# A change to a kernel

A Trainium2 kernel in raw Bass. Each change is traced through the code before it is run; then its result is given, and at the end why.

## The inputs

The reference program's inputs, by name, type and shape:

~~~text
L0_attn_x: float32 [2, 1024, 128]
L0_attn_ln_w: float32 [128]
L0_attn_ln_b: float32 [128]
L0_attn_qkv_w: float32 [384, 128]
L0_attn_qkv_b: float32 [384]
L0_attn_out_w: float32 [128, 128]
L0_attn_out_b: float32 [128]
L0_ffn_w_gate: float32 [352, 128]
L0_ffn_w_up: float32 [352, 128]
L0_ffn_w_down: float32 [128, 352]
L1_attn_gamma: float32 [1, 1, 128]
L1_attn_beta: float32 [1, 1, 128]
L1_attn_w_qkv: float32 [128, 384]
L1_attn_w_out: float32 [128, 128]
L1_attn_b_out: float32 [128]
L1_ffn_router_w: float32 [160, 128]
L1_ffn_expert_bias: float32 [160]
L1_ffn_w_gate: float32 [160, 64, 128]
L1_ffn_w_down: float32 [160, 128, 64]
L1_ffn_w_gate_shared: float32 [64, 128]
L1_ffn_w_down_shared: float32 [128, 64]
~~~

## The kernel

This version passes the check below. Parts that the changes do not touch are left out, as marked.

~~~python
import concourse.bass as bass
from concourse import mybir
from contextlib import ExitStack
F32 = mybir.dt.float32
F32R = mybir.dt.float32r
F16 = mybir.dt.float16
BF16 = mybir.dt.bfloat16
I32 = mybir.dt.int32
ALU = mybir.AluOpType
ACT = mybir.ActivationFunctionType
AX = mybir.AxisListType
P = 128
# ... lines 13 to 16 left out
):
    B, N, D = x.shape
    T = B * N
    NT = T // P
    NB = N // P
    GT = 4
    NG = NT // GT
    CH = 512
    NC = T // CH
    CB = N // CH
    RING = 6
    H0, HD0 = 16, 8
    HG = 4
    NHG = H0 // HG
    NBH = B * NHG
# ... lines 32 to 37 stand in the diff
    TIE_DOWN = 1.0 - 2.0 ** -22
    H1, HD1 = 4, 32
    SCALE1 = float(HD1) ** -0.5
    NE, INTER, _ = e_gate.shape
    NP = NE // 2
    ROUTED_SCALE = 2.5
    HALF = T // 2
    NE2 = NE - P
    EPS = 1e-5
    assert D == P and T % CH == 0 and P < NE <= 2 * P and 2 * INTER == P and HD1 * H1 == P
    es = ExitStack()
    with es:
        def sb(name, shape, dt, stack=es):
            return stack.enter_context(nc.sbuf_tensor(name, shape, dt))
        def sem(name):
            return es.enter_context(nc.semaphore(name))
        PS = es.enter_context(nc.psum_tensor("PS", [P, 8, 512], F32))
        def bank(k):
            return PS[:, k, :]
        ident = sb("ident", [P, P], F32)
        ident16 = sb("ident16", [P, P], F16)
        identr = sb("identr", [P, P], F32R)
        X = sb("X", [P, NT, D], F32)
        XN = sb("XN", [P, NT, D], F32)
        Hn = sb("Hn", [P, NT, D], F32)
        HT = sb("HT", [P, T], F32)
        stats = sb("stats", [P, NT, 6], F32)
        mv = sb("mv", [P, NT, 2], F32)
        ve = sb("ve", [P, 2, NT], F32)
        sd = sb("sd", [P, 2, NT], F32)
        ir = sb("ir", [P, 2, NT], F32)
        nt = sb("nt", [P, 2, NT], F32)
        cols = sb("cols", [P, 4], F32)
        qkvb = sb("qkvb", [P, 3 * D], F32)
        outb = sb("outb", [P, D], F32)
        outb1 = sb("outb1", [P, D], F32)
        ebias = sb("ebias", [P, NE], F32)
        qkvbr = sb("qkvbr", [P, 2, 3 * D], F32R)
        ebiasr = sb("ebiasr", [P, 2, NE], F32R)
        w1 = sb("w1", [P, 3 * D], F32)
        wo1 = sb("wo1", [P, D], F32)
        rt_raw = sb("rt_raw", [80, 2, D], F32)
        shg_raw = sb("shg_raw", [INTER, D], F32)
# ... lines 81 to 86 left out
        ph0 = ExitStack()
        qkvT = sb("qkvT", [P, 3 * D], F32, ph0)
        ss = sb("ss", [P, NG, GT * 32], F32, ph0)
        rt = sb("rt", [P, NG, GT * 32], F32, ph0)
        rn = sb("rn", [P, 2, GT * 32], F32, ph0)
        rw = sb("rw", [P, GT * 32], F32, ph0)
        V = sb("V", [P, NBH, NB, HG * HD0], F32, ph0)
        QT = sb("QT", [P, NHG, N], F16, ph0)
        KT = sb("KT", [P, NHG, N], F16, ph0)
        VS = sb("VS", [P, 2, NB, HG, 32], F32, ph0)
        rden = sb("rden", [P, 2, GT * HG], F32, ph0)
        guT = sb("guT", [P, 2, I0], F32, ph0)
        qy = sb("qy", [P, GT * I0], F32, ph0)
        qe = sb("qe", [P, GT * I0], F32, ph0)
        qs = sb("qs", [P, 128], F32, ph0)
        qi = sb("qi", [P, 128], F32, ph0)
        K4 = sb("K4", [P, 2, GT, H0, 4, HD0], F16, ph0)
        gu_raw = sb("gu_raw", [FP, 2 * FA, D], F32, ph0)
        dn_raw = sb("dn_raw", [P, I0], F32, ph0)
        Gs = sb("Gs", [P, 2, I0], F32, ph0)
        TH = sb("TH", [P, 2, I0], F32, ph0)
        pre = ExitStack()
        qkvw_raw = sb("qkvw_raw", [P, 3, D], F32, pre)
        outw_raw = sb("outw_raw", [P, D], F32, pre)
        QK0 = sb("QK0", [P, GT * 32, HD0], F32, pre)
        pre.close()
        E = sb("E", [P, RING, 3, CH], F32, ph0)
# ... lines 114 to 128 stand in the diff
        XQ, XQT = Hn, HT
        SQ = [a[:, 0:GT * 32 * HD0].rearrange("p (h d) -> p h d", d=HD0) for a in (qy, qe)]
        ph1 = ExitStack()
        XH = sb("XH", [P, T], F32R, ph1)
# ... lines 133 to 139 stand in the diff
        krec = sb("krec", [P, B], F32, ph1)
        hmask = sb("hmask", [P, P], F32, ph1)
        ctxs = sb("ctxs", [P, B, P], F32, ph1)
        mix = sb("mix", [P, B, P], F32, ph1)
        pr = sb("pr", [P, 2, 2, NE], F32, ph1)
        top = sb("top", [P, 2, 8], F32, ph1)
        rest = sb("rest", [P, 2, NE], F32, ph1)
        tsum = sb("tsum", [P, 2, 2], F32, ph1)
        cw = sb("cw", [P, 2, 2, NE], F32, ph1)
        CWT = sb("CWT", [P, 2, T], F32, ph1)
        CWB = sb("CWB", [P, 2, 2, HALF], F32, ph1)
        SHS = sb("SHS", [P, 2, CH], F32, ph1)
        wg_raw = sb("wg_raw", [P, 2, P], F32, ph1)
        wd_raw = sb("wd_raw", [P, 2, P], F32, ph1)
        wgH = sb("wgH", [P, 2, P], F32R, ph1)
        wgL = sb("wgL", [P, 2, P], F32R, ph1)
        wdH = sb("wdH", [P, 2, P], F32R, ph1)
        wdL = sb("wdL", [P, 2, P], F32R, ph1)
        SI = sb("SI", [P, 2, CH], F32, ph1)
        HM = sb("HM", [P, 4, CH], F32, ph1)
        HH = sb("HH", [P, 4, CH], F32R, ph1)
        HLo = sb("HLo", [P, 4, CH], F32R, ph1)
        MT = sb("MT", [P, T], F32, ph1)
        ph1.close()
        names = (
            "ident_dve bh_act bl_dve ld_x0 ld_x1 ld_x2 ld_x3 ld_attn ld_out ld_ffn ld_l1 consts "
            "wT_pe wT_act var_dve sd_act r1_dve xn_pool h_dve hT_pe hT_act qkv_pe qkv_act ss_dve rt_act k4_dve "
            "qkT_pe qkT_act qkT_dve fw_dve xq_dve shade_pe shade_dve th_act hq_dve "
# ... lines 168 to 174 stand in the diff
        S = {n: sem(n) for n in names}
        ld_x = [S[f"ld_x{g}"] for g in range(NG)]
        cw_dram = nc.dram_tensor("combine_weights", [NE, T], F32).ap()
        block = es.enter_context(nc.Block())
        x_t = x.rearrange("b n d -> (b n) d").rearrange("(t p) d -> p t d", p=P)
        out_t = out.rearrange("b n d -> (b n) d").rearrange("(t p) d -> p t d", p=P)
# ... lines 181 to 190 left out
        def load_combine(eng, j, q, half):
            c = slice(HALF * half, HALF * half + HALF)
            for e in range(2):
                row = cw_dram[bass.ds(j * 2 + e, 1), c]
                eng.dma_start(CWB[INTER * e:INTER * e + INTER, q, half, :], row.broadcast_to([INTER, HALF]))\
# ... lines 196 to 199 left out
        STEPS = 2 * NC
# ... lines 201 to 206 left out
        GRP = NHG * CB
        STEPS0 = GRP * NB
        STEPS1 = B * STEPS0
# ... lines 210 to 223 left out
        SHADE = [SHADE_AT[g] for g in sorted(SHADE_AT)] + [("o", B * GRP - 1)]
        TANH_AT = {g + 1: w[1] for g, w in SHADE_AT.items() if w[0] == "g"}
        @block.sync
        def _(sp):
            def load_x(g):
                sp.dma_start(X[:, GT * g:GT * g + GT, :], x_t[:, GT * g:GT * g + GT, :]).then_inc(ld_x[g], 16)
# ... lines 230 to 239 left out
            for n, a in enumerate((w_gate, w_up)):
                sp.dma_start(gu_raw[:, FA * n:FA * n + FA, :], a.rearrange("(a p) h -> p a h", p=FP))\
                  .then_inc(S["ld_ffn"], 16)
            sp.dma_start(dn_raw[:, :], w_down).then_inc(S["ld_ffn"], 16)
            for n, a in enumerate((gamma, beta)):
                sp.dma_start(cols[:, 2 + n:3 + n], a.rearrange("a b d -> d (a b)")).then_inc(S["ld_l1"], 16)
            sp.dma_start(outb1[:, :], b_out1.partition_broadcast(P)).then_inc(S["ld_l1"], 16)
            sp.dma_start(ebias[:, :], expert_bias.partition_broadcast(P)).then_inc(S["ld_l1"], 16)
            sp.dma_start(w1[:, :], w_qkv1).then_inc(S["ld_l1"], 16)
# ... lines 249 to 252 left out
            sp.wait_ge(S["x1_dve"], NT)
# ... lines 254 to 256 left out
            def store_combine(half):
                c = slice(HALF * half, HALF * half + HALF)
                sp.wait_ge(S["ct_act"], NT // 4 * (half + 1))
# ... lines 260 to 271 left out
            def loads_ahead(i, last):
                for q in range(2):
                    j = i * 2 + (2 + q)
                    sp.wait_ge(S["m_dve"], i * STEPS + (NC * q + NC // 2))
# ... lines 276 to 280 left out
                    sp.wait_ge(S["m_dve"], i * STEPS + (NC * q + NC))
                    load_combine(sp, j, q, 1)
            with sp.Fori(0, NP // 2 - 2) as i:
                loads_ahead(i, False)
            loads_ahead(NP // 2 - 2, True)
            for g in range(NG):
                sp.wait_ge(S["fo_dve"], g + 1)
                sp.dma_start(out_t[:, GT * g:GT * g + GT, :], X[:, GT * g:GT * g + GT, :]).then_inc(S["stored"], 16)
            sp.wait_ge(S["stored"], 16 * NG)
        @block.gpsimd
        def _(pool):
            nc.gpsimd.memset(ident[:, :], 0.0)
            pool.drain()
            nc.gpsimd.affine_select(out=ident[:, :], in_=ident[:, :], compare_op=ALU.not_equal, fill=1.0,
# ... lines 295 to 308 left out
            for g in range(NG):
                pool.wait_ge(S["r1_dve"], g // CB + 1)
                for t in range(GT * g, GT * g + GT):
                    last = nc.gpsimd.tensor_scalar(XN[:, t, :], X[:, t, :], mv[:, t, 0:1], ir[:, 0, t:t + 1],
                                                   ALU.subtract, ALU.mult)
                last.then_inc(S["xn_pool"], 1)
            pool.wait_ge(S["qkv_act"], NT)
            for n in range(2, NBH):
                pool.wait_ge(S["av_pe"], CB * NB * (n - 1))
                stage_v(n, n % 2)
            pool.wait_ge(S["x1_dve"], NT)
            nc.gpsimd.memset(hmask[:, :], 0.0)
            nc.gpsimd.memset(SHS[:, :, :], 0.0)
            pool.drain()
            for h in range(H1):
                r = slice(HD1 * h, HD1 * h + HD1)
                last = nc.gpsimd.memset(hmask[r, r], 1.0)
# ... lines 326 to 336 stand in the diff
                return nc.scalar.activation(dst, src, ACT.Copy)
            def roots(n, tiles):
                act.wait_ge(S["var_dve"], n)
                gs = slice(tiles[0], tiles[-1] + 1)
                nc.scalar.activation(sd[:, :, gs], ve[:, :, gs], ACT.Sqrt).then_inc(S["sd_act"], 1)
            def h_T(g):
                act.wait_ge(S["hT_pe"], g + 1)
                nc.scalar.activation(HT[:, CH * g:CH * g + CH], bank(2 + g % 2), ACT.Identity,
                                     bias=cols[:, 1:2], scale=cols[:, 0:1]).then_inc(S["hT_act"], 1)
            def heads(g, tiles=range(GT)):
                for j in tiles:
                    t = GT * g + j
                    act.wait_ge(S["qkv_pe"], t + 1)
                    src = bank(4 + t % 2)
                    qk = src[:, 0:2 * D].rearrange("p (h d) -> p h d", d=HD0)
                    copy(QK[g][:, 32 * j:32 * j + 32, :], qk)
                    nc.scalar.activation(SQ[g % 2][:, 32 * j:32 * j + 32, :], qk, ACT.Square)
                    copy(V[:, NHG * (t // NB):NHG * (t // NB) + NHG, t % NB, :], src[:, 2 * D:3 * D].rearrange("p (n w) -> p n w", n=NHG))\
# ... lines 355 to 357 left out
            copy(qkvT[:, :], bank(0)[:, 0:3 * D]).then_inc(S["wT_act"], 1)
            act.wait_ge(S["ld_attn"], 64)
            copy(qkvbr[:, 0, :], qkvb[:, :]).then_inc(S["bh_act"], 1)
            h_T(0)
            h_T(1)
            roots(2, range(NB, NT))
# ... lines 364 to 366 left out
            def head_T(t):
                k = t % NB
                act.wait_ge(S["qkT_pe"], t + 1)
                src = bank(6 + t % 2).bitcast(F16).rearrange("p (w n t) -> p w n t", w=2, n=NHG)
                copy(KT[:, :, P * k:P * k + P], src[:, 1, :, :])
                copy(QT[:, :, P * k:P * k + P], src[:, 0, :, :]).then_inc(S["qkT_act"], 1)
# ... lines 373 to 379 left out
            def half_tanh(t):
                act.wait_ge(S["shade_dve"], SHADE.index(("g", t)) + 1)
# ... lines 382 to 387 left out
            copy(outT[:, :], bank(1)[:, 0:D])
            copy(rT[:, :], bank(0)[:, 0:NE])
            copy(shgT[:, :], bank(0)[:, NE:NE + INTER])
            act.wait_ge(S["shd_zero"], 1)
            copy(shdT[0:INTER, :], bank(0)[0:INTER, 256:256 + P]).then_inc(S["w2T_act"], 1)
# ... lines 393 to 405 left out
            def x_T(g):
                act.wait_ge(S["xT_pe"], g + 1)
                copy(XH[:, CH * g:CH * g + CH], bank(2)).then_inc(S["xH_act"], 1)
                act.wait_ge(S["h1_pe"], g + 1)
                nc.scalar.activation(HT[:, CH * g:CH * g + CH], bank(3), ACT.Identity,
# ... lines 411 to 417 left out
            copy(rTr[:, 0, :], rT[:, :])
            copy(shgTr[:, 0, :], shgT[:, :])
            copy(ebiasr[:, 0, :], ebias[:, :]).then_inc(S["bh_act"], 1)
            act.wait_ge(S["ld_l1"], 16 * 9)
            for t in range(NT):
# ... lines 423 to 430 stand in the diff
                    x_T(t // GT - 2)
            x_T(NG - 2)
            roots(B + NG, range(NT - GT, NT))
            def by_expert(r):
                act.wait_ge(S["ct_pe"], r + 1)
# ... lines 436 to 444 stand in the diff
            def exp_k(b):
                act.wait_ge(S["km_dve"], b + 1)
                nc.scalar.activation(EK[:, b, :], PS[:, 0:CB, :], ACT.Exp,
                                     bias=kmax[:, b:b + 1], accum_out=ksum[:, b:b + 1]).then_inc(S["ek_act"], 1)
            def exp_T(g, k):
                act.wait_ge(S["ekT_pe"], g + 1)
                copy(EKt[:, GT * g:GT * g + GT, :], bank(k).rearrange("p (t n) -> p t n", t=GT))\
                    .then_inc(S["ekT_act"], 1)
            def shared(c):
                act.wait_ge(S["sh_pe"], max(2 * c, 1))
# ... lines 455 to 470 stand in the diff
            v1(3, 2)
            by_expert(1)
            probabilities(4)
            exp_T(0, 6)
            exp_T(1, 2)
# ... lines 476 to 489 left out
            def w_high(n, what, q, at_bank):
                act.wait_ge(S["wg_pe"], n)
                for dst, at in what:
                    last = copy(dst[:, q[at], :], bank(6 + at_bank)[:, P * at:P * at + P])
# ... lines 494 to 497 left out
            def high(slot, count):
                act.wait_ge(S["m_dve"], count + 1)
                copy(HH[:, slot % 4, :], HM[:, slot % 4, :]).then_inc(S["hi_act"], 1)
# ... lines 501 to 508 left out
            def expert_steps(i, last):
                for s in range(STEPS):
# ... lines 511 to 514 left out
                    q = s // NC
                    if s % NC == 0 and not (last and q == 1):
                        what = ((wdH, 1),) if last else ((wgH, 0), (wdH, 1))
                        w_high(i * 2 + (3 + q), what, (q, 1 - q), q)
            with act.Fori(0, NP // 2 - 1) as i:
                expert_steps(i, False)
            expert_steps(NP // 2 - 1, True)
            for c in range(NC):
                act.wait_ge(S["d_pe"], NC * (NP - 1) + c + 1)
                copy(MT[:, CH * c:CH * c + CH], bank(c)).then_inc(S["mt_act"], 1)
        @block.vector
        def _(dve):
            TT, TS, STT = nc.vector.tensor_tensor, nc.vector.tensor_scalar, nc.vector.scalar_tensor_tensor
            def norm_stats(tiles):
                gs = slice(tiles[0], tiles[-1] + 1)
                for t in tiles:
                    if t % GT == 0:
                        dve.wait_ge(ld_x[t // GT], 16)
                    nc.vector.bn_stats(stats[:, t, :], X[:, t, :])
# ... lines 534 to 538 left out
                TS(ve[:, 1, gs], mv[:, gs, 1], 1.0 + EPS, EPS * EPS, ALU.mult, ALU.add).then_inc(S["var_dve"], 1)
# ... lines 540 to 556 left out
            def quantise(dst, src, parts, blocks):
# ... lines 558 to 580 left out
                return TT(dst, y, s.unsqueeze(2).broadcast_to(wide), ALU.mult)
            dve.wait_ge(S["consts"], 1)
            nc.vector.tensor_copy(ident16[:, :], ident[:, :])
            nc.vector.tensor_copy(identr[:, :], ident[:, :]).then_inc(S["ident_dve"], 1)
            for b in range(B):
                norm_stats(range(NB * b, NB * b + NB))
                norm_roots(b + 1, range(NB * b, NB * b + NB))
                for t in range(NB * b, NB * b + NB):
# ... lines 589 to 591 left out
                    if t % GT == GT - 1:
                        last.then_inc(S["h_dve"], 1)
# ... lines 594 to 596 left out
            def square_sums(g):
                dve.wait_ge(S["qkv_act"], GT * (g + 1))
                nc.vector.tensor_reduce(ss[:, g, :], SQ[g % 2], AX.X, ALU.add)
                dve.drain()
                nc.vector.tensor_scalar_max(ss[:, g, :], ss[:, g, :], 1e-24).then_inc(S["ss_dve"], 1)
            def split_heads(g):
# ... lines 603 to 605 left out
                TT(qk, qk, rn[:, g % 2, :].unsqueeze(2).broadcast_to([P, GT * 32, HD0]), ALU.mult)
# ... lines 607 to 612 left out
            def head_rows(t):
                g, j = t // GT, t % GT
                src = HL[:, g % 2, j, 0, :, :, :].rearrange("p h s d -> p h (s d)")
                nc.vector.tensor_copy(Q4[:, g % 2, j, :, :, :].rearrange("p h (u s) d -> p h u (s d)", u=2),
                                      src.unsqueeze(2).broadcast_to([P, H0, 2, 2 * HD0]))
                for part in range(2):
                    src = HL[:, g % 2, j, 1, :, part, :].unsqueeze(2).broadcast_to([P, H0, 2, HD0])
                    last = nc.vector.tensor_copy(K4[:, g % 2, j, :, 2 * part:2 * part + 2, :], src)
                last.then_inc(S["k4_dve"], 1)
            def head_T(t):
                k = t % NB
                dve.wait_ge(S["qkT_pe"], t + 1)
                src = bank(6 + t % 2).bitcast(F16).rearrange("p (w n t) -> p w n t", w=2, n=NHG)
                nc.vector.tensor_copy(KT[:, :, P * k:P * k + P], src[:, 1, :, :])
                nc.vector.tensor_copy(QT[:, :, P * k:P * k + P], src[:, 0, :, :]).then_inc(S["qkT_dve"], 1)
            def filled(kind, n):
                dve.wait_ge(S["shade_pe"], SHADE.index((kind, n)) + 1)
                return bank(7)
            def divide(m):
                b, n, c = m // GRP, m // CB % NHG, m % CB
                src = filled("o", m).rearrange("p (t c w) -> p (t c) w", t=GT, c=HG)
                nc.vector.reciprocal(rden[:, m % 2, :], src[:, :, HD0])
                dve.drain()
                dst = AO[:, b, GT * c:GT * c + GT, n, :].rearrange("p t (c d) -> p t c d", c=HG)
                src = src.rearrange("p (t c) w -> p t c w", c=HG)
                rd = rden[:, m % 2, :].rearrange("p (t c) -> p t c", c=HG)
                TT(dst, src[:, :, :, 0:HD0], rd.unsqueeze(3).broadcast_to([P, GT, HG, HD0]),
                   ALU.mult).then_inc(S["shade_dve"], 1)
            def output(m):
                dve.wait_ge(S["av_pe"], NB * (m + 1))
                nc.vector.tensor_copy(OS[:, m % 2, :], bank(6)).then_inc(S["oc_dve"], 1)
            def second_keys(n):
                nc.vector.tensor_copy(KT[:, n, :], filled("k", n).bitcast(F16)).then_inc(S["shade_dve"], 1)
            def second_queries(n):
                nc.vector.tensor_copy(QT[:, n, :], filled("q", n).bitcast(F16)).then_inc(S["shade_dve"], 1)
# ... lines 648 to 655 stand in the diff
                nc.vector.tensor_copy(Gs[:, t % 2, :], filled("g", t)[:, 0:I0]).then_inc(S["shade_dve"], 1)
            def hidden(t):
                dve.wait_ge(S["th_act"], t + 1)
                STT(Gs[:, t % 2, :], TH[:, t % 2, :], 1.0, Gs[:, t % 2, :], ALU.add, ALU.mult)
                dve.drain()
                STT(HF[:, t, :], Gs[:, t % 2, :], 0.5, filled("u", t)[:, 0:I0], ALU.mult, ALU.mult)\
                    .then_inc(S["shade_dve"], 1)
            def quantise_down():
                dve.wait_ge(S["ld_ffn"], 48)
                dn = dn_raw[:, :].rearrange("p (b k) -> p b k", k=BLK)
                quantise(dn, dn, P, I0 // BLK).then_inc(S["fw_dve"], 1)
                dve.drain()
            def quantise_gate_up(w):
                gu = gu_raw[:, FA * w:FA * w + FA, :].rearrange("p a (b k) -> p (a b) k", k=BLK)
                quantise(gu, gu, FP, FA * D // BLK).then_inc(S["fw_dve"], 1)
                dve.drain()
            def quantise_x(g):
                dve.wait_ge(S["hT_pe"], NG)
                dve.wait_ge(S["xn_pool"], g + 1)
                v = [a[:, GT * g:GT * g + GT, :].rearrange("p t (b k) -> p (t b) k", k=BLK) for a in (XQ, XN)]
                quantise(v[0], v[1], P, GT * D // BLK).then_inc(S["xq_dve"], 1)
                dve.drain()
            def quantise_hidden(t, n):
                dve.drain()
                v = HF[:, t:t + n, :].rearrange("p t (b k) -> p (t b) k", k=BLK)
                quantise(v, v, P, n * I0 // BLK).then_inc(S["hq_dve"], n)
                dve.drain()
            def residual():
                dve.wait_ge(S["ld_out"], 32)
                dve.drain()
                TT(X[:, :, :], X[:, :, :], XN[:, :, :], ALU.add)
                dve.drain()
                TT(X[:, :, :], X[:, :, :], outb[:, :].unsqueeze(1).broadcast_to([P, NT, D]), ALU.add)
# ... lines 689 to 701 left out
            def first_heads(t):
                src = filled("h", t).bitcast(F16).rearrange("p (w n t) -> p w n t", w=2, n=NHG)
                nc.vector.tensor_copy(KT[:, :, P * t:P * t + P], src[:, 1, :, :])
                nc.vector.tensor_copy(QT[:, :, P * t:P * t + P], src[:, 0, :, :]).then_inc(S["shade_dve"], 1)
# ... lines 706 to 823 left out
            def x1(t):
                dve.wait_ge(S["ff_pe"], t + 1)
                TT(X[:, t, :], X[:, t, :], bank(t % 2)[:, 0:D], ALU.add).then_inc(S["x1_dve"], 1)
            def norms(tiles):
                for t in tiles:
                    norm(XN, 0, t)
                    last = norm(Hn, 1, t)
                if t % GT == GT - 1:
                    last.then_inc(S["h_dve"], 1)
            def x_low(g):
                dve.wait_ge(S["xH_act"], g + 1)
                c = slice(CH * g, CH * g + CH)
                TT(XL[:, c], bank(2), XH[:, c].bitcast(F32), ALU.subtract).then_inc(S["xL_dve"], 1)
            def choose(r):
# ... lines 838 to 844 left out
                nc.vector.reduce_sum(ts, top[:, :, :], AX.X)
# ... lines 846 to 856 left out
            for t in range(NT):
# ... lines 858 to 862 left out
                if g >= 0:
                    if t % GT == 0:
                        norm_roots(B + g + 1, range(GT * g, GT * g + GT))
# ... lines 866 to 871 left out
            x_low(NG - 2)
            def k_max(b):
                dve.wait_ge(S["k_pe"], CB * (b + 1))
                nc.vector.tensor_reduce(kmax[:, b:b + 1], PS[:, 0:CB, :], AX.XY, ALU.max, negate=True)\
                    .then_inc(S["km_dve"], 1)
            def context(b):
                dve.wait_ge(S["cx_pe"], b + 1)
                TT(ctxs[:, b, :], bank(2 + b)[:, 0:P], hmask[:, :], ALU.mult).then_inc(S["cx_dve"], 1)
# ... lines 880 to 885 stand in the diff
            choose(0)
            x_low(NG - 1)
            k_max(1)
            for r in range(1, 6):
                choose(r)
            dve.wait_ge(S["ek_act"], B)
            nc.vector.reciprocal(krec[:, :], ksum[:, :])
            dve.drain()
            nc.vector.tensor_scalar_mul(krec[:, :], krec[:, :], SCALE1)
            dve.drain()
            dve.wait_ge(S["hmask_pool"], 1)
            context(0)
            choose(6)
# ... lines 899 to 904 stand in the diff
                for dst, hi, at in what:
                    last = TT(dst[:, q[at], :], bank(6 + at_bank)[:, P * at:P * at + P], hi[:, q[at], :].bitcast(F32),
                              ALU.subtract)
                last.then_inc(S["wgl_dve"], 1)
            def weigh(slot, count, loaded):
                q, half, c = slot // NC % 2, slot // 2 % 2, slot % 2
# ... lines 911 to 913 left out
                TT(HM[:, slot % 4, :], SI[:, slot % 2, :], CWB[:, q, half, CH * c:CH * c + CH], ALU.mult)\
                    .then_inc(S["m_dve"], 1)
# ... lines 916 to 925 left out
            def expert_steps(i, last):
                for s in range(STEPS):
# ... lines 928 to 932 left out
                    q = s // NC
                    if s % NC == 0 and not (last and q == 1):
                        what = ((wdL, wdH, 1),) if last else ((wgL, wgH, 0), (wdL, wdH, 1))
                        w_low(i * 2 + (3 + q), what, (q, 1 - q), q)
            with dve.Fori(0, NP // 2 - 1) as i:
                expert_steps(i, False)
            expert_steps(NP // 2 - 1, True)
            dve.wait_ge(S["res_pool"], 1)
            for g in range(NG):
                dve.wait_ge(S["fo_pe"], g + 1)
                xs = X[:, GT * g:GT * g + GT, :]
                TT(xs, xs, bank(4 + g).rearrange("p (t n) -> p t n", t=GT), ALU.add).then_inc(S["fo_dve"], 1)
        @block.tensor
        def _(pe):
            MM, TR = nc.tensor.matmul, nc.tensor.transpose
            pe.wait_ge(S["consts"], 1)
            pe.wait_ge(S["ld_attn"], 64)
            for a in range(3):
                last = TR(bank(0)[:, P * a:P * a + P], qkvw_raw[:, a, :], ident[:, :])
            last.then_inc(S["wT_pe"], 1)
            def h_T(g):
                pe.wait_ge(S["h_dve"], g + 1)
                if g >= 2:
                    pe.wait_ge(S["hT_act"], g - 1)
                for j in range(GT):
                    last = TR(bank(2 + g % 2)[:, P * j:P * j + P], Hn[:, GT * g + j, :], ident[:, :])
                last.then_inc(S["hT_pe"], 1)
            def qkv(g):
                pe.wait_ge(S["hT_act"], g + 1)
                for j in range(GT):
# ... lines 963 to 965 left out
                    o = bank(4 + t % 2)[:, 0:3 * D]
                    MM(o, HT[:, P * t:P * t + P], qkvT[:, :], start=True, stop=False)
                    for part in range(2):
                        last = MM(o, identr[:, :], qkvbr[:, part, :], start=False, stop=(part == 1))
                    last.then_inc(S["qkv_pe"], 1)
            def heads_T(t):
# ... lines 972 to 978 left out
                for n in range(NHG):
# ... lines 980 to 982 left out
                    TR(dst[:, P * n:P * n + P], q, ident16[:, :])
                    last = TR(dst[:, P * (NHG + n):P * (NHG + n + 1)], k, ident16[:, :])
                last.then_inc(S["qkT_pe"], 1)
            def scores(g):
                if g >= 2:
                    pe.wait_ge(S["exp_act"], g - 1)
                for u in range(3 * g, min(3 * g + 3, UNITS)):
                    st, h = u // HG, u % HG
                    b, n, c, k = st // STEPS0, st // (CB * NB) % NHG, st // NB % CB, st % NB
                    if GT <= st < NB and h == 0:
                        pe.wait_ge(S["shade_dve"], SHADE.index(("h", st)) + 1)
                    if b == 1 and st % (CB * NB) == 0 and h == 0:
                        pe.wait_ge(S["shade_dve"], SHADE.index(("q", n)) + 1)
                    r = slice(32 * h, 32 * h + 32)
                    last = MM(bank(3 * (g % 2) + u % 3), KT[r, n, P * k:P * k + P], QT[r, n, CH * c:CH * c + CH],
                              start=True, stop=True)
                last.then_inc(S["qk_pe"], 1)
            def values(st):
                m, k = st // NB, st % NB
                s = m // CB % 2
                if st % (CB * NB) == 0:
                    pe.wait_ge(S["vs_pool"], m // CB + 1)
                if k == 0 and m >= 1:
                    pe.wait_ge(S["oc_dve"], m)
                for c in range(HG):
                    u = HG * st + c
                    last = MM(PS[32 * c:32 * c + 32, 6, :], VS[:, s, k, c, :], E[:, u // 3 % RING, u % 3, :],
                              start=(k == 0), stop=(k == NB - 1), skip_group_check=True)
                last.then_inc(S["av_pe"], 1)
            def bank_free(kind, n):
                at = SHADE.index((kind, n))
                if at:
                    pe.wait_ge(S["shade_dve"], at)
                return bank(7)
            def out_T(m):
                o = bank_free("o", m)
                pe.wait_ge(S["oc_dve"], m + 1)
                for j in range(GT):
                    last = TR(o[:, P * j:P * j + P], OS[:, m % 2, P * j:P * j + P], ident[:, :])
                last.then_inc(S["shade_pe"], 1)
            def second_heads_T(kind, n):
                o = bank_free(kind, n).bitcast(F16)
                pe.wait_ge(S["k4_dve"], NT)
                for k in range(NB):
                    t = NB + k
                    hs = slice(HG * n, HG * n + HG)
                    src = (K4 if kind == "k" else Q4)[:, t // GT % 2, t % GT, hs, :, :].rearrange("p c s d -> p (c s d)")
                    last = TR(o[:, P * k:P * k + P], src, ident16[:, :])
                last.then_inc(S["shade_pe"], 1)
            def gate_up_T(w):
                o = bank_free("w", w)
                pe.wait_ge(S["fw_dve"], 2 + w * 1)
                for a in range(FA):
                    last = TR(o[:, FP * a:FP * a + FP], gu_raw[:, FA * w + a, :], ident[0:FP, 0:FP])
                last.then_inc(S["shade_pe"], 1)
# ... lines 1038 to 1045 stand in the diff
                pe.wait_ge(S["xq_dve"], g + 1)
                for j in range(GT):
                    last = TR(o[:, P * j:P * j + P], XQ[:, GT * g + j, :], ident[:, :])
                last.then_inc(S["shade_pe"], 1)
            def gate_up(kind, t):
                MM(bank_free(kind, t)[:, 0:I0], XQT[:, P * t:P * t + P], guT[:, 0 if kind == "g" else 1, :],
# ... lines 1052 to 1068 left out
            def attention():
# ... lines 1070 to 1079 left out
                out_T(B * GRP - 1)
            def first_heads_T(t):
                o = bank_free("h", t).bitcast(F16)
                pe.wait_ge(S["k4_dve"], t + 1)
                for n in range(NHG):
# ... lines 1085 to 1087 left out
                    TR(o[:, P * n:P * n + P], q, ident16[:, :])
                    last = TR(o[:, P * (NHG + n):P * (NHG + n + 1)], k, ident16[:, :])
# ... lines 1090 to 1098 left out
            TR(bank(1)[:, 0:P], outw_raw[:, :], ident[:, :])
            pe.wait_ge(S["ld_l1"], 16 * 9)
            for a in range(2):
                TR(bank(0)[:, 80 * a:80 * a + 80], rt_raw[:, a, :], ident[0:80, 0:80])
            TR(bank(0)[:, NE:NE + INTER], shg_raw[:, :], ident[0:INTER, 0:INTER])
            TR(bank(0)[0:INTER, 256:256 + P], shd_raw[:, :], ident[:, :]).then_inc(S["w2T_pe"], 1)
# ... lines 1105 to 1111 left out
            pe.wait_ge(S["qkT_act"], by_act(GT))
            pe.wait_ge(S["qkT_dve"], by_dve(GT))
            pe.wait_ge(S["qkv_act"], NT)
            attention()
            pe.wait_ge(S["hq_dve"], NT)
            pe.wait_ge(S["shade_dve"], len(SHADE))
# ... lines 1118 to 1149 stand in the diff
            def route(r):
                pe.wait_ge(S["xL_dve"], r // 2 + 1)
                if r >= 2:
                    pe.wait_ge(S["pr_act"], r - 1)
                for t in range(2):
                    tt = 2 * r + t
                    o = bank(4 + r % 2)[:, NE * t:NE * t + NE]
                    c = slice(P * tt, P * tt + P)
                    MM(o, XH[:, c], rTr[:, 0, :], start=True, stop=False)
                    MM(o, XL[:, c], rTr[:, 0, :], start=False, stop=False)
                    MM(o, XH[:, c], rTr[:, 1, :], start=False, stop=False)
                    for part in range(2):
                        last = MM(o, identr[:, :], ebiasr[:, part, :], start=False, stop=(part == 1))
                last.then_inc(S["rt_pe"], 1)
            for t in range(NT + 1):
                if t < NT:
# ... lines 1166 to 1170 left out
            def combine_T(r):
# ... lines 1172 to 1174 left out
                for t in range(2):
                    w = cw[:, r % 2, t, :]
                    TR(bank(7)[:, P * t:P * t + P], w[:, 0:P], ident[:, :])
                    last = TR(bank(7)[0:NE2, P * (2 + t):P * (3 + t)], w[:, P:NE], ident[:, :])
                last.then_inc(S["ct_pe"], 1)
            def k_T(b):
                for c in range(CB):
# ... lines 1182 to 1189 stand in the diff
                    last = MM(bank(k)[:, P * j:P * j + P], HT[:, P * t:P * t + P], w1[:, 2 * D:3 * D],
                              start=True, stop=True)
                last.then_inc(S["v_pe"], 1)
            def exp_T(g, k):
                for j in range(GT):
                    n = GT * (g % CB) + j
                    last = TR(bank(k)[:, P * j:P * j + P], EK[:, g // CB, P * n:P * n + P], ident[:, :])
                last.then_inc(S["ekT_pe"], 1)
            def context(b):
                for k in range(NB):
                    t = NB * b + k
                    last = MM(bank(2 + b)[:, 0:P], V1[:, t, :], EKt[:, t, :], start=(k == 0), stop=(k == NB - 1))
                last.then_inc(S["cx_pe"], 1)
# ... lines 1203 to 1208 stand in the diff
                o, c = bank(4 + c % 2)[0:INTER, :], slice(CH * c, CH * c + CH)
                MM(o, shgTr[:, 0, :], XH[:, c], start=True, stop=False)
                MM(o, shgTr[:, 0, :], XL[:, c], start=False, stop=False)
                MM(o, shgTr[:, 1, :], XH[:, c], start=False, stop=True).then_inc(S["sh_pe"], 1)
            pe.wait_ge(S["bl_dve"], 2)
            route(0)
            route(1)
            pe.wait_ge(S["x1_dve"], NT)
# ... lines 1217 to 1240 stand in the diff
            exp_T(0, 6)
            pe.wait_ge(S["v_act"], 4)
            exp_T(1, 2)
            exp_T(2, 3)
            route(5)
            combine_T(2)
            pe.wait_ge(S["ekT_act"], 1)
            exp_T(3, 6)
            combine_T(3)
            pe.wait_ge(S["ekT_act"], 2)
            context(0)
            route(6)
            combine_T(4)
            pe.wait_ge(S["ekT_act"], NG)
            context(1)
            route(7)
# ... lines 1257 to 1268 stand in the diff
            def weights_T(gate_q, down_q, loads, at_bank):
                gate_n, down_n = loads
                last = None
                o = bank(6 + at_bank)
                if gate_q is not None:
                    pe.wait_ge(S[f"wgl{gate_q}"], gate_n)
                    last = TR(o[:, 0:P], wg_raw[:, gate_q, :], ident[:, :])
                if down_q is not None:
                    pe.wait_ge(S[f"wdl{down_q}"], down_n)
                    last = TR(o[:, P:2 * P], wd_raw[:, down_q, :], ident[:, :])
                last.then_inc(S["wg_pe"], 1)
            weights_T(0, 0, (16, 16), 0)
            for c in range(NC):
                pe.wait_ge(S["sh_act"], c + 1)
                MM(bank(c), shdT[:, :], SHS[:, c % 2, :], start=False, stop=False,
                   skip_group_check=True).then_inc(S["sh_pe"], 1)
                if c + 2 < NC:
                    shared_gate(c + 2)
            def gate(slot, count, q):
                if count is not None:
                    pe.wait_ge(S["s_act"], count)
                c = slice(CH * (slot % NC), CH * (slot % NC) + CH)
                o = bank(4 + slot % 2)
                MM(o, wgH[:, q, :], XH[:, c], start=True, stop=False)
                MM(o, wgH[:, q, :], XL[:, c], start=False, stop=False)
                MM(o, wgL[:, q, :], XH[:, c], start=False, stop=True).then_inc(S["g_pe"], 1)
            def down(slot, count, q, stop):
                pe.wait_ge(S["lo_dve"], count + 1)
                o, s = bank(slot % NC), slot % 4
                MM(o, wdH[:, q, :], HH[:, s, :], start=False, stop=False, skip_group_check=True)
                MM(o, wdH[:, q, :], HLo[:, s, :], start=False, stop=False, skip_group_check=True)
                MM(o, wdL[:, q, :], HH[:, s, :], start=False, stop=stop, skip_group_check=True)\
                    .then_inc(S["d_pe"], 1)
            pe.wait_ge(S["ct_act"], NT // 2)
            weights_T(1, None, (16, None), 1)
            pe.wait_ge(S["wgl_dve"], 1)
            pe.wait_ge(S["sh_act"], NC)
            for s in range(AHEAD):
                gate(s, s - 1 if s >= 2 else None, 0)
            def expert_steps(i, last):
                for s in range(STEPS):
                    q, c = s // NC, s % NC
# ... lines 1311 to 1315 left out
                    if not (last and s + AHEAD >= STEPS):
                        gate(s + AHEAD, i * STEPS + (s + AHEAD - 1), (s + AHEAD) // NC % 2)
            with pe.Fori(0, NP // 2 - 1) as i:
                expert_steps(i, False)
            expert_steps(NP // 2 - 1, True)
            for g in range(NG):
                pe.wait_ge(S["mt_act"], g + 1)
                for j in range(GT):
                    t = GT * g + j
                    last = TR(bank(4 + g)[:, P * j:P * j + P], MT[:, P * t:P * t + P], ident[:, :])
# ... lines 1326 to 1349 left out
~~~

## The check

Each version is built for the chip and then run in the instruction-level simulator with its race detector on. The run must end, and the outputs must be finite and agree with the reference within bounds. A version can fail by a data race, a semaphore race, a deadlock, NaN or inf, wrong values, a read of memory that it has not written, or a refusal by the build. The simulator fills memory that was never written with NaN and refuses most reads of bytes that still belong to an earlier tile.

## Change 1, to the kernel above

~~~diff
--- before.py
+++ after.py
@@ -32,6 +32,7 @@
     SCALE0 = float(HD0) ** 0.5
     I0 = w_gate.shape[0]
     FP, FA = 88, I0 // 88
+    DA, DR = I0 // P, I0 % P
     BLK = 16
     GRID_MAX = 6.0
     MAGIC = 1.5 * 2.0 ** 22
@@ -114,15 +115,14 @@
         OS = sb("OS", [P, 2, CH], F32, ph0)
         outT = sb("outT", [P, D], F32, ph0)
         AO = sb("AO", [P, B, NB, NHG, HG * HD0], F32, ph0)
-        dnT = sb("dnT", [FP, FA, P], F32, ph0)
+        dnT = sb("dnT", [P, DA + 1, P], F32, ph0)
         pre = ExitStack()
         QK1 = sb("QK1", [P, 2, GT * 32, HD0], F32, pre)
         HL = sb("HL", [P, 2, GT, 2, H0, 2, HD0], F16, pre)
         Q4 = sb("Q4", [P, 2, GT, H0, 4, HD0], F16, pre)
         pre.close()
         HF = sb("HF", [P, NT, I0], F32, ph0)
-        hT = sb("hT", [FP, 2, FA, P], F32, ph0)
-        aoT = sb("aoT", [P, 2, P], F32, ph0)
+        hT = sb("hT", [P, 2, DA + 2, P], F32, ph0)
         QKb = sb("QKb", [P, GT * 32, HD0], F32, ph0)
         ph0.close()
         QK = [QK0[:, :, :], QKb[:, :, :], QK1[:, 0], QK1[:, 1]]
@@ -133,7 +133,8 @@
         XL = sb("XL", [P, T], F32R, ph1)
         EK = sb("EK", [P, B, N], F32, ph1)
         EKt = sb("EKt", [P, NT, P], F32, ph1)
-        Q1 = sb("Q1", [P, T], F32, ph1)
+        wqT = sb("wqT", [P, P], F32, ph1)
+        M2 = sb("M2", [P, B, P], F32, ph1)
         V1 = sb("V1", [P, NT, P], F32, ph1)
         kmax = sb("kmax", [P, B], F32, ph1)
         ksum = sb("ksum", [P, B], F32, ph1)
@@ -168,7 +169,7 @@
             "vs_pool qk_pe exp_act av_pe oc_dve shd_zero "
             "ffT_pe ffT_act ff_pe x1_dve "
             "w2T_pe w2T_act xT_pe xH_act xL_dve h1_pe h1_act rt_pe pr_act cp_dve ct_pe ct_act "
-            "k_pe km_dve ek_act q_pe q_act v_pe v_act ekT_pe ekT_act cx_pe cx_dve mix_pe mix_dve "
+            "k_pe km_dve ek_act qw_pe qw_act m2_pe m2_dve v_pe v_act ekT_pe ekT_act cx_pe cx_dve mix_pe mix_dve "
             "sh_pe sh_act hmask_pool res_pool cws0 cws1 cwl00 cwl01 cwl10 cwl11 wgl0 wgl1 wdl0 wdl1 wg_pe wgh_act wgl_dve "
             "g_pe d_pe s_act m_dve hi_act lo_dve mt_act fo_pe fo_dve stored"
         ).split()
@@ -326,11 +327,12 @@
             last.then_inc(S["hmask_pool"], 1)
             pool.drain()
             pool.wait_ge(S["ld_l1"], 16 * 9)
-            pool.wait_ge(S["h_dve"], 2 * NG)
-            nc.gpsimd.tensor_tensor(X[:, :, :], X[:, :, :], XN[:, :, :], ALU.add)
-            pool.drain()
-            nc.gpsimd.tensor_tensor(X[:, :, :], X[:, :, :], outb1[:, :].unsqueeze(1).broadcast_to([P, NT, D]),
-                                    ALU.add).then_inc(S["res_pool"], 1)
+            for t in range(NT):
+                pool.wait_ge(S["m_dve"], NC * NP // NT * t + NC)
+                nc.gpsimd.tensor_tensor(X[:, t, :], X[:, t, :], XN[:, t, :], ALU.add)
+                pool.drain()
+                last = nc.gpsimd.tensor_tensor(X[:, t, :], X[:, t, :], outb1[:, :], ALU.add)
+            last.then_inc(S["res_pool"], 1)
         @block.scalar
         def _(act):
             def copy(dst, src):
@@ -423,8 +425,9 @@
                 act.wait_ge(S["ffT_pe"], t + 1)
                 if t >= 2:
                     act.wait_ge(S["ff_pe"], t - 1)
-                copy(hT[:, t % 2, :, :], bank(4 + t % 2)[0:FP, :].rearrange("p (a n) -> p a n", a=FA))
-                copy(aoT[:, t % 2, :], bank(6 + t % 2)[:, 0:P]).then_inc(S["ffT_act"], 1)
+                src = bank(4 + t % 2).rearrange("p (a n) -> p a n", a=DA + 2)
+                copy(hT[:, t % 2, 0:DA + 1, :], src[:, 0:DA + 1, :])
+                copy(hT[0:DR, t % 2, DA + 1, :], src[0:DR, DA + 1, :]).then_inc(S["ffT_act"], 1)
                 if t % GT == 1 and t > GT:
                     roots(B + t // GT, range(t // GT * GT - GT, t // GT * GT))
                 if t % GT == 0 and t >= 2 * GT:
@@ -436,9 +439,9 @@
                 c = slice(2 * P * r, 2 * P * r + 2 * P)
                 copy(CWT[:, 0, c], bank(7)[:, 0:2 * P])
                 copy(CWT[0:NE2, 1, c], bank(7)[0:NE2, 2 * P:4 * P]).then_inc(S["ct_act"], 1)
-            def q1(c, k):
-                act.wait_ge(S["q_pe"], c + 1)
-                copy(Q1[:, CH * c:CH * c + CH], bank(k)).then_inc(S["q_act"], 1)
+            def query_weights(k):
+                act.wait_ge(S["qw_pe"], 1)
+                copy(wqT[:, :], bank(k)[:, 0:P]).then_inc(S["qw_act"], 1)
             def v1(g, k):
                 act.wait_ge(S["v_pe"], g + 1)
                 copy(V1[:, GT * g:GT * g + GT, :], bank(k).rearrange("p (t n) -> p t n", t=GT)).then_inc(S["v_act"], 1)
@@ -455,16 +458,13 @@
                 nc.scalar.activation(SHS[0:INTER, c % 2, :], bank(4 + c % 2)[0:INTER, :], ACT.Silu).then_inc(S["sh_act"], 1)
             probabilities(0)
             probabilities(1)
-            q1(0, 2)
-            q1(1, 3)
+            query_weights(7)
             exp_k(0)
             x_T(NG - 1)
             v1(0, 6)
             v1(1, 7)
             exp_k(1)
             probabilities(2)
-            q1(2, 6)
-            q1(3, 2)
             by_expert(0)
             probabilities(3)
             v1(2, 3)
@@ -648,8 +648,9 @@
             def gate_up_weights(w):
                 nc.vector.tensor_copy(guT[:, w, :], filled("w", w)[:, 0:I0]).then_inc(S["shade_dve"], 1)
             def down_weights():
-                src = filled("w", 2)[0:FP, :].rearrange("p (a n) -> p a n", a=FA)
-                nc.vector.tensor_copy(dnT[:, :, :], src).then_inc(S["shade_dve"], 1)
+                src = filled("w", 2)[:, 0:(DA + 1) * P].rearrange("p (a n) -> p a n", a=DA + 1)
+                nc.vector.tensor_copy(dnT[:, 0:DA, :], src[:, 0:DA, :])
+                nc.vector.tensor_copy(dnT[0:DR, DA, :], src[0:DR, DA, :]).then_inc(S["shade_dve"], 1)
             def inputs_T(g):
                 nc.vector.tensor_copy(XQT[:, CH * g:CH * g + CH], filled("x", g)).then_inc(S["shade_dve"], 1)
             def gate_out(t):
@@ -880,6 +881,9 @@
             def mixed(b):
                 dve.wait_ge(S["mix_pe"], b + 1)
                 TS(mix[:, b, :], bank((6, 2)[b])[:, 0:P], krec[:, b:b + 1], None, ALU.mult).then_inc(S["mix_dve"], 1)
+            def query_mixed(b):
+                dve.wait_ge(S["m2_pe"], b + 1)
+                nc.vector.tensor_copy(M2[:, b, :], bank((6, 2)[b])[:, P:2 * P]).then_inc(S["m2_dve"], 1)
             norm_roots(B + NG, range(NT - GT, NT))
             norms(range(NT - GT, NT))
             k_max(0)
@@ -899,6 +903,8 @@
             context(1)
             mixed(0)
             mixed(1)
+            query_mixed(0)
+            query_mixed(1)
             choose(7)
             def w_low(n, what, q, at_bank):
                 dve.wait_ge(S["wgh_act"], n)
@@ -1038,8 +1044,9 @@
             def down_T():
                 o = bank_free("w", 2)
                 pe.wait_ge(S["fw_dve"], 1)
-                for a in range(FA):
-                    last = TR(o[0:FP, P * a:P * a + P], dn_raw[:, FP * a:FP * a + FP], ident[:, :])
+                for a in range(DA):
+                    TR(o[:, P * a:P * a + P], dn_raw[:, P * a:P * a + P], ident[:, :])
+                last = TR(o[0:DR, P * DA:P * DA + P], dn_raw[:, P * DA:I0], ident[:, :])
                 last.then_inc(S["shade_pe"], 1)
             def inputs_T(g):
                 o = bank_free("x", g)
@@ -1118,32 +1125,30 @@
             def ff_T(t):
                 if t >= 2:
                     pe.wait_ge(S["ffT_act"], t - 1)
-                for a in range(FA):
-                    TR(bank(4 + t % 2)[0:FP, P * a:P * a + P], HF[:, t, FP * a:FP * a + FP], ident[:, :])
+                o = bank(4 + t % 2)
+                for a in range(DA):
+                    TR(o[:, P * a:P * a + P], HF[:, t, P * a:P * a + P], ident[:, :])
                 b, k = t // NB, t % NB
-                TR(bank(6 + t % 2)[:, 0:P], AO[:, b, k, :, :].rearrange("p n w -> p (n w)"), ident[:, :])\
-                    .then_inc(S["ffT_pe"], 1)
+                TR(o[:, P * DA:P * DA + P], AO[:, b, k, :, :].rearrange("p n w -> p (n w)"), ident[:, :])
+                TR(o[0:DR, P * (DA + 1):P * (DA + 2)], HF[:, t, P * DA:I0], ident[:, :]).then_inc(S["ffT_pe"], 1)
             def ff_mm(t):
                 pe.wait_ge(S["ffT_act"], t + 1)
                 if t >= 2:
                     pe.wait_ge(S["x1_dve"], t - 1)
-                for a in range(FA):
-                    MM(bank(t % 2)[:, 0:D], hT[:, t % 2, a, :], dnT[:, a, :], start=(a == 0), stop=False)
-                MM(bank(t % 2)[:, 0:D], aoT[:, t % 2, :], outT[:, :], start=False, stop=True)\
-                    .then_inc(S["ff_pe"], 1)
+                o = bank(t % 2)[:, 0:D]
+                for a in range(DA):
+                    MM(o, hT[:, t % 2, a, :], dnT[:, a, :], start=(a == 0), stop=False)
+                MM(o, hT[:, t % 2, DA, :], outT[:, :], start=False, stop=False)
+                MM(o, hT[0:DR, t % 2, DA + 1, :], dnT[0:DR, DA, :], start=False, stop=True).then_inc(S["ff_pe"], 1)
             def x_T(g):
                 pe.wait_ge(S["h_dve"], NG + g + 1)
                 if g >= 1:
                     pe.wait_ge(S["xL_dve"], g)
-                if g == NG - 1:
-                    pe.wait_ge(S["q_act"], 1)
                 for j in range(GT):
                     last = TR(bank(2)[:, P * j:P * j + P], XN[:, GT * g + j, :], ident[:, :])
                 last.then_inc(S["xT_pe"], 1)
                 if g >= 1:
                     pe.wait_ge(S["h1_act"], g)
-                if g == NG - 1:
-                    pe.wait_ge(S["q_act"], 2)
                 for j in range(GT):
                     last = TR(bank(3)[:, P * j:P * j + P], Hn[:, GT * g + j, :], ident[:, :])
                 last.then_inc(S["h1_pe"], 1)
@@ -1182,8 +1187,8 @@
                     n = CB * b + c
                     MM(bank(c), w1[:, D:2 * D], HT[:, CH * n:CH * n + CH], start=True, stop=True)\
                         .then_inc(S["k_pe"], 1)
-            def q_T(c, k):
-                MM(bank(k), w1[:, 0:D], HT[:, CH * c:CH * c + CH], start=True, stop=True).then_inc(S["q_pe"], 1)
+            def query_weights_T(k):
+                TR(bank(k)[:, 0:P], w1[:, 0:D], ident[:, :]).then_inc(S["qw_pe"], 1)
             def v_tiles(g, k):
                 for j in range(GT):
                     t = GT * g + j
@@ -1203,6 +1208,9 @@
             def mix_w(b):
                 pe.wait_ge(S["cx_dve"], b + 1)
                 MM(bank((6, 2)[b])[:, 0:P], ctxs[:, b, :], wo1[:, :], start=True, stop=True).then_inc(S["mix_pe"], 1)
+            def query_mix(b):
+                pe.wait_ge(S["mix_dve"], b + 1)
+                MM(bank((6, 2)[b])[:, P:2 * P], wqT[:, :], mix[:, b, :], start=True, stop=True).then_inc(S["m2_pe"], 1)
             def shared_gate(c):
                 if c >= 2:
                     pe.wait_ge(S["sh_act"], c - 1)
@@ -1217,24 +1225,21 @@
             pe.wait_ge(S["h1_act"], NG - 1)
             k_T(0)
             pe.wait_ge(S["xL_dve"], NG - 1)
-            q_T(0, 2)
-            q_T(1, 3)
+            query_weights_T(7)
             v_tiles(0, 6)
+            pe.wait_ge(S["qw_act"], 1)
             v_tiles(1, 7)
             x_T(NG - 1)
             route(2)
             pe.wait_ge(S["ek_act"], 1)
             pe.wait_ge(S["h1_act"], NG)
             k_T(1)
+            pe.wait_ge(S["xL_dve"], NG)
+            route(3)
             pe.wait_ge(S["v_act"], 2)
-            q_T(2, 6)
-            pe.wait_ge(S["xL_dve"], NG)
-            q_T(3, 2)
-            route(3)
             combine_T(0)
             v_tiles(2, 3)
             route(4)
-            pe.wait_ge(S["q_act"], 4)
             v_tiles(3, 2)
             combine_T(1)
             pe.wait_ge(S["ek_act"], B)
@@ -1257,12 +1262,14 @@
             combine_T(5)
             mix_w(0)
             mix_w(1)
+            query_mix(0)
+            query_mix(1)
             pe.wait_ge(S["pr_act"], NT // 2)
             shared_gate(0)
             shared_gate(1)
             for c in range(NC):
-                pe.wait_ge(S["mix_dve"], c // CB + 1)
-                MM(bank(c), mix[:, c // CB, :], Q1[:, CH * c:CH * c + CH], start=True, stop=False,
+                pe.wait_ge(S["m2_dve"], c // CB + 1)
+                MM(bank(c), M2[:, c // CB, :], HT[:, CH * c:CH * c + CH], start=True, stop=False,
                    skip_group_check=True)
             combine_T(6)
             combine_T(7)
~~~

### Trace

1. The diff in order.
   - DA, DR are new: I0 // 128 and I0 % 128.
   - `dnT` and `hT` are reshaped to 128 partitions, and `aoT` goes. `Q1` becomes `wqT` and `M2`. Allocations after them shift.
   - Semaphores `q_pe`/`q_act` become `qw_*` and `m2_*`.
   - The Pool residual runs per tile, paced by `m_dve`.
   - ACT's ff copies read banks 4/5 only; `q1` becomes `query_weights(7)`.
   - DVE `down_weights` uses 128-row blocks; `query_mixed` is new.
   - PE `down_T`, `ff_T`, `ff_mm` use 128-row blocks. `x_T` loses its `q_act` waits. `query_weights_T` and `query_mix` are new. The calls are reordered, and the loop reads `M2` and `HT`.

2. Sizes. The four output banks, 80+80 router rows and 512-column chunks fit T=2048, B=2, NT=16, NG=NC=4, CB=2, NB=8, NE=160, NP=80. FA blocks of 128 columns fill one bank, so FA=4 and I0=352. Hence DA=2, DR=96, and `a=DA + 2` gives 4×128=512 columns, one bank.

3. Down weights. `down_T` writes bank 7 columns 0:256 on 128 rows, then `o[0:DR, 256:384]` from `dn_raw[:, 256:352]`. DVE copies `src[:, 0:2]` and `src[0:96, 2]`. Are rows 96..127 of slot 2 ever read? `ff_mm` uses `dnT[0:DR, DA, :]`, so no.

4. `ff_T(t)`, t=0: bank 4 receives HF columns 0:128 and 128:256, AO in slot 2, HF 256:352 on rows 0:96 of slot 3, with `ffT_pe` on the last. ACT copies slots 0..2 and then rows 0:96 of slot 3. At t=2 PE waits `ffT_act` 1 before rewriting bank 4, and at t=15 it waits 14, covering tile 13 in bank 5. ACT's increment is on the second copy; the Trainium skill (PSUM) states ScalarE's queue is strict FIFO. ACT waits `ff_pe` t-1 before reusing the hT slot. `ff_mm` has start at a=0, then AO×outT, then K=96 with stop. The contraction covers 128+128+96 rows in matching order. This matches the old sum.

5. Do the shifted addresses create a new overlap? With `dnT` 512 bytes smaller, HF and hT keep their offsets from the QK1/HL/Q4 start. Those three take 8192 each, 24576 in all; HF 22528 + hT 4096 = 26624, so QKb still starts beyond Q4. Only hT meets Q4's tail, and hT is written after attention.

6. In ph1, XH, XL, EK, EKt fill 0..32768 unchanged, `wqT` ends at 33280, `M2` at 34304, V1 at 42496. `wqT`/`M2` lie over VS (31744..39936), last read by attention matmuls; their writers follow `qw_pe` and `m2_pe`, issued after those matmuls. `pr` moves over qy/qe, quantise scratch: ACT writes `pr` after `rt_pe`, which PE issues after `wait_ge(S["hq_dve"], NT)`. hmask and SHS are written after `x1_dve` NT. HLo and MT, over outT/AO/dnT/HF, come with the expert steps. Only XH and XL are written during the ff loop, and they have not moved. Peak space falls.

7. Bank 7 at `query_weights_T(7)`: its last readers were DVE shade copies, waited by `wait_ge(S["shade_dve"], len(SHADE))`. w1 is loaded, since PE waited `ld_l1` 144. PE then waits `qw_act` 1 before `v_tiles(1, 7)`. On ACT that needs `probabilities(0)`, `probabilities(1)`, whose routes are already issued. Bank 6 for `v_tiles(0, 6)`: `out_T` waited `oc_dve` for the last output. Both banks are clear.

8. `x_T(3)` without `q_act`: bank 2's previous content is `x_T(2)`, read by ACT and then by `x_low(2)`; `xL_dve` 3 covers both. Bank 3 is covered by `h1_act` 3. The q matmuls that needed the removed waits are gone.

9. Later banks. `v_tiles(2, 3)` follows `h1_act` 4; `v_tiles(3, 2)` follows `xL_dve` 4; `combine_T(0)` in bank 7 follows `v_act` 2; `exp_T(0, 6)` follows that same wait; `exp_T(1, 2)`, `exp_T(2, 3)` follow `v_act` 4. No bank is rewritten with a reader outstanding.

10. Could the new order deadlock? PE issues `k_T(1)`, waits `xL_dve` 4, then `route(3)`. `x_low(3)` on DVE follows `k_max(0)` and `choose(0)`, and needs `xH_act` 4; ACT gives that after `query_weights` and `exp_k(0)`, from `x_T(3)` already issued. `route(3)` needs `pr_act` 2, already given. `v_act` 2 follows ACT's `x_T(3)`. ACT then does `exp_k(1)` (k_T(1) issued), `probabilities(2)`, and `by_expert(0)`, which needs `combine_T(0)`, issued after `v_act` 2. `route(4)` needs `pr_act` 3, before `by_expert(0)` on ACT. No cycle in the printed waits; bodies of `choose` and `probabilities` are partly left out.

11. Mixing. `mix_w(0)` fills bank 6 columns 0:128, `mix_w(1)` bank 2. `query_mix(0)` waits `mix_dve` 1 and writes bank 6 columns 128:256; `query_mix(1)` waits 2. Its start flag clears bits over the bank, but the first result is already evacuated and nothing accumulates there. DVE runs `mixed(0)`, `mixed(1)`, `query_mixed(0)`, `query_mixed(1)`, then `choose(7)`: PE needs no `choose(7)` before `m2_pe`. The final loop at c=2 writes bank 2 after `m2_dve` 2. `weights_T` in bank 6 follows that wait too. Banks 0,1 were freed by `ek_act` 2, bank 3 by `cx_dve` 2.

12. Values. Old: sum over d of mix[d,m]·Q1[d,t], Q1 = w1qᵀ·HT. New: wqT[d,k]=w1[k,d], M2[k,m]=Σ_d wqT[d,k]·mix[d,m], then M2ᵀ·HT. Equal up to fp32 rounding. HT holds all four layer-1 chunks, as PE waited `h1_act` 4, and no printed line rewrites it.

13. Pool residual. Waits are 20t+4: 4, 24, ..., 304; `m_dve` reaches 320. Is losing `h_dve` 8 a race with norms writing XN or reading X? The first `m_dve` hangs on gate matmuls using XH/XL, which need `x_T(3)` after `h_dve` 8, so the order holds through PE and ACT. Each tile's drain also completes the previous tile's last add, and tile 15's last add carries `res_pool`. Operands are SBUF only. DVE waits `res_pool` only after all 320 increments, so there is no cycle.

14. Weighing: the riskiest new accesses are bank 6 and 2 reuse around `query_mix`, closed by `pe.wait_ge(S["mix_dve"], b + 1)` and the loop's `m2_dve` wait. The removed `h_dve` wait is carried by the chain in step 13. No fault was found; the forecast is a pass, the remaining doubt being in omitted lines.

Verdict before the run: it passes the check (chance of passing: 88 in 100).

### Result

The version passed the check.

## Why change 1 passed

A near version failed with a data race:

~~~text
PsumBankConflict: PSUM bank conflict (core 0): PE WRITE(PS) and the earlier Activation READ(PS) both use PSUM bank 7, partitions 0-31, and nothing orders them: the earlier instruction is Activation instruction #308 and engine PE is only synchronized with Activation instructions through #306.
Prior Instruction I-1084 : ACT Activation wait:S[v_pe]>=2 out=[dt.float32@V1_set+512:[[2048, 128], [1, 512]]] in=[dt.float32@PS_set+3584:[[4096, 128], [1, 512]], 0, 1, 0] func=ActivationFunctionType.Copy  update:S[v_act]++1
[cut]
~~~

From that version to this one (the hunks that bear on the fault; 7 others are left out):

~~~diff
--- before.py
+++ after.py
@@ -1232,4 +1237,5 @@
             pe.wait_ge(S["xL_dve"], NG)
             route(3)
+            pe.wait_ge(S["v_act"], 2)
             combine_T(0)
             v_tiles(2, 3)
~~~

The tightest place is bank 7 between `v1(1, 7)` and `combine_T(0)`. PE's `v_tiles(1, 7)` fills the bank, ACT copies it into V1, and `combine_T(0)` then writes `bank(7)`. The line that holds is `pe.wait_ge(S["v_act"], 2)`, standing directly before `combine_T(0)`.

The near version differs here only by lacking that wait, and its run fails on bank 7. The prior access is the ACT read at `PS_set+3584` (7 × 512) into `V1_set+512` with `wait:S[v_pe]>=2`, so it is `v1(1, 7)`, instruction #308. PE was synchronized through #306, likely the last ACT instruction of `x_T(NG - 1)`, followed by the two `v1` copies. The PE write is not named in the printed part; likely it is `combine_T(0)`. Before the change the same wait stood ahead of `q_T(2, 6)`, which preceded `combine_T(0)`.

The deciding rule comes from the message: two engines on one PSUM bank and partitions must be ordered. The Trainium skill's PSUM page agrees: hardware does not arbitrate and raises `PSUM_COLLISION`. The other edits hold by the printed waits: `mix_dve`, `m2_dve`, `ffT_act`, and `m_dve` for the Pool residual. Chip behaviour: not run.

The trace in hindsight. The forecast was right. Step 9 decided it: "`combine_T(0)` in bank 7 follows `v_act` 2", the wait missing from the near version, though step 14 ranked banks 6 and 2 as riskier.

Step 5, "Only hT meets Q4's tail": HF also overlaps Q4. Q4 spans 16384 to 24576 from the start of QK1, and HF spans 0 to 22528; that relation is unchanged.

Step 6, "`pr` moves over qy/qe": `pr` takes 2560 bytes from about 45080, inside qy (42880 to 48512), so not qe. The closing `hq_dve` wait still covers it.

Step 10 rested partly on the left-out bodies of `choose` and `probabilities`, step 13 on that of `weigh`. The pass settles both doubts for the simulator.

To carry over. When matmuls that carried a wait are removed or moved, check for each PSUM bank they preceded that the next TensorE write still waits for the last ScalarE read of that bank.
